# A change to a kernel

A Trainium2 kernel in Tile for eight cores. Each change is traced through the code before it is run; then its result is given, and at the end why.

## The inputs

From the reference program:

~~~python
kernel_name = 'mk_adaln_d1_jaxref_r2_8eb56f'
_drawn_inputs = setup_float32
def setup_float32(seed: int=0):
    np.random.seed(seed)
    _w = jnp.asarray
    def _L0_attn_setup():
        import jax, jax.numpy as jnp
        import numpy as np
        DIM = 512
        EPS = 1e-12
        def _rmsnorm(x, gamma):
            norm = jnp.sqrt(jnp.sum(x * x, axis=-1, keepdims=True))
            scale = jnp.asarray(np.sqrt(x.shape[-1]), x.dtype)
            return x / jnp.maximum(norm, EPS) * scale * gamma
        key = jax.random.key(0)
        k1, k2, k3 = jax.random.split(key, 3)
        b, n, d = (2, 2048, DIM)
        x = jax.random.normal(k1, (b, n, d), dtype=jnp.float32)
        w_qkva = jax.random.normal(k2, (3 * d, d), dtype=jnp.float32) * (1.0 / np.sqrt(d))
        gamma = jnp.ones((d,), dtype=jnp.float32)
        return {'x': x, 'gamma': gamma, 'w_qkva': w_qkva}
    _L0_attn_in = _L0_attn_setup()
    def _L0_ffn_setup():
        import jax, jax.numpy as jnp
        import numpy as np
        K = 2
        CAP_FACTOR = 1.25
        key = jax.random.key(0)
        ks = jax.random.split(key, 6)
        B, T, C, H, E = (8, 1024, 512, 2048, 8)
        return {'x': jax.random.normal(ks[0], (B, T, C), dtype=jnp.float32), 'Wr': jax.random.normal(ks[1], (C, E), dtype=jnp.float32) * 0.02, 'W1': jax.random.normal(ks[2], (E, C, H), dtype=jnp.float32) * 0.02, 'b1': jax.random.normal(ks[3], (E, H), dtype=jnp.float32) * 0.02, 'W2': jax.random.normal(ks[4], (E, H, C), dtype=jnp.float32) * 0.02, 'b2': jax.random.normal(ks[5], (E, C), dtype=jnp.float32) * 0.02}
    _L0_ffn_in = _L0_ffn_setup()
    _L0_c = _w((lambda *s: np.random.randn(*s).astype(np.float32) * 0.05)(4, 512))
    _L0_wmod = _w((lambda *s: np.random.randn(*s).astype(np.float32) * 0.05)(512, 6 * 512) * 512 ** (-0.5))
    _d = {'L0_attn_x': _L0_attn_in['x'], 'L0_attn_gamma': _L0_attn_in['gamma'], 'L0_attn_w_qkva': _L0_attn_in['w_qkva'], 'L0_ffn_Wr': _L0_ffn_in['Wr'], 'L0_ffn_W1': _L0_ffn_in['W1'], 'L0_ffn_b1': _L0_ffn_in['b1'], 'L0_ffn_W2': _L0_ffn_in['W2'], 'L0_ffn_b2': _L0_ffn_in['b2'], 'L0_c': _L0_c, 'L0_wmod': _L0_wmod}
    _x0 = _d['L0_attn_x']
    _d['L0_attn_x'] = jax.random.normal(jax.random.fold_in(jax.random.key(0), 1), (4, 2048, 512), dtype=_x0.dtype)
    del _x0
    return _d
def setup_float32(seed=0):
    import zlib
    import numpy as np
    out = dict(_drawn_inputs(seed))
    spreads = {'L0_attn_gamma': (1.0, 0.2)}
    factors = {'L0_ffn_Wr': 4.154,
     'L0_ffn_W1': 4.39,
     'L0_ffn_b1': 8.0,
     'L0_ffn_W2': 3.63,
     'L0_ffn_b2': 26.619}
    for name, (base, spread) in spreads.items():
        noise = np.random.default_rng([zlib.crc32(name.encode()), seed]).standard_normal(out[name].shape)
        drawn = base * np.exp(spread * noise) if base else spread * noise
        out[name] = jnp.asarray(drawn.astype(out[name].dtype))
    for name, factor in factors.items():
        out[name] = (out[name] * factor).astype(out[name].dtype)
    return out
def setup_inputs():
    return {k: jnp.asarray(v).astype(jnp.bfloat16) for k, v in setup_float32(0).items()}
~~~

## The kernel

This version passes the check below. Parts that the changes do not touch are left out, as marked.

~~~python
import numpy as np
import concourse.bass as bass
from concourse import mybir
F32 = mybir.dt.float32
F16 = mybir.dt.float16
BF16 = mybir.dt.bfloat16
I32 = mybir.dt.int32
ACT = mybir.ActivationFunctionType
ALU = mybir.AluOpType
AX = mybir.AxisListType
NB, T, D, E, H, CAP = 4, 2048, 512, 8, 2048, 320
NC = 8
TL = T // NC
SP = 107
NS = 3 * SP
ALL = ("core_a", "core_b", "hbm")
def input_shard_spec():
    return {
        "L0_attn_x": (None, ALL, None),
        "L0_ffn_W1": (ALL, None, None),
        "L0_ffn_b1": (ALL, None),
        "L0_ffn_W2": (ALL, None, None),
        "L0_ffn_b2": (ALL, None),
    }
def _tables():
    p = np.arange(128)
    t = np.arange(TL)
    f16, f32 = np.float16, np.float32
    r = np.arange(8)
    h128 = np.zeros((128, 128 + 2 * TL), f16)
    h128[:, 0:128] = np.eye(128)
    for j in range(2):
        h128[:, 128 + j * TL : 128 + (j + 1) * TL] = 2 * p[:, None] + j <= t[None, :]
    f128 = np.zeros((128, 128 + 8 + 8 + 3), f32)
    f128[:, 0:128] = np.eye(128)
    f128[:, 128:136] = r * NS - 1.0
    f128[:, 136:144] = -1e-6 * r
    f128[:SP, 144:147] = 3 * np.arange(SP)[:, None] + np.arange(3)[None, :]
    f8 = np.broadcast_to((3 * np.arange(SP)[None, :] + np.arange(3)[:, None]).reshape(1, NS), (8, NS)).astype(f32).copy()
    h8 = np.zeros((8, 17), f16)
    h8[:, 0:8] = r[:, None] < r[None, :]
    h8[:, 8:16] = r[:, None] <= r[None, :]
    h8[:, 16] = 256.0 * r
    core = np.zeros((8, 128, 104), f32)
    for c in range(8):
        m = np.zeros((8, 8), f32)
        m[:, 0:4] = ((r > 0) & (r < c))[:, None]
        m[:, 4:8] = (r < c)[:, None]
        n = np.zeros((4, 8), f32)
        n[:] = (r > 0) & (r >= c)
        core[c, :, 0:64] = m.reshape(64)
        core[c, :, 64:96] = n.reshape(32)
        core[c, :, 96:104] = r < c
    return dict(h128=h128, f128=f128, f8=f8, h8=h8, core=core)
def kernel(tc, ins, outs):
    nc = tc.nc
    V, S, G, PE = nc.vector, nc.scalar, nc.gpsimd, nc.tensor
    out = outs[0]
    x_in, gamma, wqkva = ins["L0_attn_x"], ins["L0_attn_gamma"], ins["L0_attn_w_qkva"]
    wr_in, w1_in, b1_in = ins["L0_ffn_Wr"], ins["L0_ffn_W1"], ins["L0_ffn_b1"]
    w2_in, b2_in, c_in, wmod_in = ins["L0_ffn_W2"], ins["L0_ffn_b2"], ins["L0_c"], ins["L0_wmod"]
    tb = {k: nc.inline_tensor(v, name="tbl_" + k) for k, v in _tables().items()}
    Xd = [nc.dram_tensor(f"xd{b}", [8, 128, 1024], F16) for b in range(NB)]
    Yd = [nc.dram_tensor(f"yd{b}", [8, SP, 3 * D], BF16) for b in range(NB)]
    Od = [nc.dram_tensor(f"od{b}", [8, 128, 1024], BF16) for b in range(NB)]
# ... lines 66 to 69 left out
    ):
        ev = [K.tile([8, 8, 128], F32, name=f"ev{b}") for b in range(NB)]
        incs = [K.tile([8, TL], F16, name=f"inc{b}") for b in range(NB)]
        tots = [K.tile([8, 8], F32, name=f"tots{b}") for b in range(NB)]
        shared = [z[:] for z in ev + incs + tots] + [z[:] for z in Xd + Yd + Od]
        pid = nc.sync.partition_id()
        xt = [K.tile([128, 2, D], BF16, name=f"x{b}") for b in range(NB)]
        def load(name, shape, dt, src, **kw):
            t_ = K.tile(shape, dt, name=name, **kw)
            nc.sync.dma_start(out=t_[:], in_=src)
            return t_
        def loadx(b):
            nc.sync.dma_start(out=xt[b][:], in_=x_in[b].rearrange("(p j) d -> p j d", j=2))
        wraw = K.tile([128, 12, D], BF16, name="wraw", tag="w2")
        wqv = wqkva.rearrange("(m p) d -> p m d", p=128)
        def loadw(g):
            nc.sync.dma_start(out=wraw[:, 4 * g : 4 * g + 4, :], in_=wqv[:, 4 * g : 4 * g + 4, :])
        loadx(0)
        crow = load("crow", [4, D], BF16, c_in[:, :])
        h128 = load("h128", [128, 128 + 2 * TL], F16, tb["h128"][:, :])
        gT0 = load("gT0", [128, 4], BF16, gamma.rearrange("(k p) -> p k", p=128))
        wmv = wmod_in.rearrange("(k p) n -> p k n", p=128)
        wma = K.tile([128, 4, 1024], BF16, name="wma", tag="h1")
        nc.sync.dma_start(out=wma[:], in_=wmv[:, :, 0:1024])
        loadw(2)
        loadw(1)
# ... lines 96 to 98 left out
        wmb = K.tile([128, 4, 2048], BF16, name="wmb", tag="w1")
        nc.sync.dma_start(out=wmb[:], in_=wmv[:, :, 1024:3072])
        coret = K.tile([128, 104], F32, name="coret")
        nc.sync.dma_start(out=coret[:], in_=tb["core"][bass.ds(pid, 1), :, :].rearrange("o p f -> (o p) f"))
        loadx(2)
        wr0 = load("wr0", [128, 4, 8], BF16, wr_in.rearrange("(k p) e -> p k e", p=128))
        f8 = load("f8", [8, NS], F32, tb["f8"][:, :])
        h8 = load("h8", [8, 17], F16, tb["h8"][:, :])
        b1T0 = load("b1T0", [128, 16], BF16, b1_in[0].rearrange("(k p) -> p k", p=128))
        b2T0 = load("b2T0", [128, 4], BF16, b2_in[0].rearrange("(k p) -> p k", p=128))
        loadx(3)
        id16, U = h128[:, 0:128], h128[:, 128:].rearrange("p (j t) -> p j t", j=2)
        ident, rowadd, tie, slotv = f128[:, 0:128], f128[:, 128:136], f128[:, 136:144], f128[0:SP, 144:147]
        cM = coret[:, 0:64].rearrange("p (r i) -> p r i", r=8)
        cN = coret[:, 64:96].rearrange("p (i r) -> p i r", i=4)
        cB = coret[:, 96:104]
        ones32 = K.tile([128, 128], F32, name="ones32")
        zeros = K.tile([128, TL], F32, name="zeros")
        mhalf = K.tile([128, 2], F32, name="mhalf")
        idb = K.tile([128, 128], BF16, name="idb")
        gT = K.tile([128, 4], F32, name="gT")
# ... lines 120 to 122 left out
        scT = K.tile([128, 4, 4], F16, name="scT")
        scB = K.tile([128, 4, 4, 128], F16, name="scB")
        modT = K.tile([128, 24, 4], F32, name="modT")
        Abc = K.tile([128, NB, D], F16, name="Abc")
        Sbc = K.tile([128, NB, D], F16, name="Sbc")
        wT = K.tile([128, 4, 3 * D], F16, name="wT")
        gaT = K.tile([128, 4, 4], F32, name="gaT")
        gbT = K.tile([128, 4, 4], F32, name="gbT")
        gbb = K.tile([128, 4, 4], F32, name="gbb")
        A2s = K.tile([128, 4, 4], F32, name="A2s")
        b1T = K.tile([128, 16], F32, name="b1T")
        b2T = K.tile([128, 4], F32, name="b2T")
        wrf = K.tile([128, 4, NB, 8], F32, name="wrf")
        wx = K.tile([128, 4, NB, 2, 8], F16, name="wx")
        wg = K.tile([128, 4, NB, 2, 8], F16, name="wg")
        wsum = K.tile([128, NB, 8], F32, name="wsum")
        cst = K.tile([128, NB, 8], F32, name="cst")
        x1 = [K.tile([128, 2, D], F32, name=f"x1_{b}") for b in range(NB)]
        st = [dict() for _ in range(NB)]
        def silu_c():
            sig = K.tile([4, D], F32, name="sigc")
            S.activation(sig[:], crow[:], ACT.Sigmoid)
            V.tensor_copy(idb[:], id16)
            sc = K.tile([4, D], F16, name="sc")
            V.tensor_tensor(sc[:], crow[:], sig[:], ALU.mult)
            pt = P.tile([128, 4, 4], F16, name="tpc", tag="sm")
            for k in range(4):
                PE.transpose(pt[:, k, :], sc[:, k * 128 : (k + 1) * 128], id16[0:4, 0:4])
            V.tensor_copy(scT[:], pt[:])
            V.tensor_copy(scB[:], scT[:].unsqueeze(3).to_broadcast([128, 4, 4, 128]))
            V.tensor_copy(gT[:], gT0[:])
        def modbc(b):
            for n in range(2):
                pm = P.tile([128, D], F32, name="pmb", tag="mm", bufs=4)
                for k in range(4):
                    PE.matmul(pm[:], scB[:, k, b, :], wma[:, k, n * D : (n + 1) * D], start=k == 0, stop=k == 3)
                if n == 0:
                    S.copy(Sbc[:, b, :], pm[:])
                else:
                    S.activation(Abc[:, b, :], pm[:], ACT.Identity, bias=ones32[:, 0:1])
        def w_transposes(g):
            for h in range(2):
                pw = P.tile([128, 2, 4, 128], BF16, name="pw", tag="tp")
                for i in range(2):
                    k = 2 * h + i
                    for m in range(4):
                        PE.transpose(pw[:, i, m, :], wraw[:, 4 * g + m, k * 128 : (k + 1) * 128], idb[:])
                for i in range(2):
                    k = 2 * h + i
                    dst, src = wT[:, k, g * D : (g + 1) * D], pw[:, i].rearrange("p m c -> p (m c)")
                    if i:
                        S.activation(dst, src, ACT.Copy, scale=gT[:, k : k + 1])
                    else:
                        V.tensor_scalar(dst, src, gT[:, k : k + 1], None, ALU.mult)
        def mod2():
            pm = P.tile([128, 16, 4], F32, name="pm", tag="sm")
            for m in range(16):
                for k in range(4):
                    PE.matmul(pm[:, m, :], wmb[:, k, m * 128 : (m + 1) * 128], scT[:, k, :], start=k == 0, stop=k == 3)
            S.copy(modT[:, 8:24, :], pm[:])
            yield
            for dst, lo in ((gaT, 8), (gbT, 20)):
                sgn = W.tile([128, 4, 4], F32, name="sgn")
                V.tensor_scalar(sgn[:], modT[:, lo : lo + 4, :], 0.0, 2.0, ALU.is_ge, ALU.mult)
                mag = W.tile([128, 4, 4], F32, name="mag")
                V.scalar_tensor_tensor(mag[:], modT[:, lo : lo + 4, :], -1.0, modT[:, lo : lo + 4, :], ALU.mult, ALU.max)
                V.tensor_scalar(mag[:], mag[:], 0.25, None, ALU.max)
                V.scalar_tensor_tensor(dst[:], sgn[:], -1.0, mag[:], ALU.add, ALU.mult)
            V.tensor_scalar(A2s[:], modT[:, 16:20, :], 1.0, None, ALU.add)
            wr32 = K.tile([128, 4, 8], F32, name="wr32")
            V.tensor_copy(wr32[:], wr0[:])
            bc = [128, 4, NB, 8]
            wrb = wr32[:].unsqueeze(2).to_broadcast(bc)
            V.tensor_tensor(wrf[:], wrb, A2s[:].unsqueeze(3).to_broadcast(bc), ALU.mult)
            V.tensor_copy(wx[:, :, :, 0, :], wrf[:])
            V.tensor_tensor(wx[:, :, :, 1, :], wrf[:], wx[:, :, :, 0, :], ALU.subtract)
            wgf = K.tile(bc, F32, name="wgf")
            V.tensor_tensor(wgf[:], wrf[:], gaT[:].unsqueeze(3).to_broadcast(bc), ALU.mult)
            V.tensor_copy(wg[:, :, :, 0, :], wgf[:])
            V.tensor_tensor(wg[:, :, :, 1, :], wgf[:], wg[:, :, :, 0, :], ALU.subtract)
            wsb = K.tile(bc, F32, name="wsb")
            V.tensor_tensor(wsb[:], wrb, modT[:, 12:16, :].unsqueeze(3).to_broadcast(bc), ALU.mult)
            yield
            pc = P.tile([128, 2, NB, 8], F32, name="pc", tag="sm")
            for n, src in enumerate((wrf, wsb)):
                for k in range(4):
                    PE.matmul(pc[:, n], ones32[:], src[:, k], start=k == 0, stop=k == 3)
            V.tensor_copy(wsum[:], pc[:, 0])
            V.tensor_tensor(cst[:], pc[:, 1], tie.unsqueeze(1).to_broadcast([128, NB, 8]), ALU.add)
            V.tensor_copy(b1T[:], b1T0[:])
            V.tensor_copy(b2T[:], b2T0[:])
            V.tensor_tensor(gbb[:], gbT[:], b2T[:].unsqueeze(2).to_broadcast([128, 4, 4]), ALU.mult)
        def s1(b):
            src = xt[b]
            bs = W.tile([128, 2, 6], F32, name="bs")
            mv = W.tile([128, 2, 2], F32, name="mv")
            for j in range(2):
                V.bn_stats(bs[:, j, :], src[:, j, :])
            for j in range(2):
                V.bn_aggr(mv[:, j, :], bs[:, j, :])
            ve = W.tile([128, 2], F32, name="ve")
            V.tensor_scalar(ve[:], mv[:, :, 1], 1e-5, None, ALU.add)
            rs = W.tile([128, 2], F32, name="rs")
            G.tensor_tensor(rs[:], ve[:], mhalf[:], ALU.pow)
            yield
            nm = W.tile([128, 2], F32, name="nm")
            V.scalar_tensor_tensor(nm[:], mv[:, :, 0], -1.0, rs[:], ALU.mult, ALU.mult)
            h = W.tile([128, 2, D], F16, name="h")
            for j in range(2):
                V.tensor_scalar(h[:, j, :], src[:, j, :], rs[:, j : j + 1], nm[:, j : j + 1], ALU.mult, ALU.add)
            sq = W.tile([128, D], BF16, name="sq", bufs=1)
            n2 = W.tile([128, 2], F32, name="n2")
            for j in range(2):
                V.tensor_tensor(h[:, j, :], h[:, j, :], Abc[:, b, :], ALU.mult)
                V.tensor_tensor(h[:, j, :], h[:, j, :], Sbc[:, b, :], ALU.add)
                S.activation(sq[:], h[:, j, :], ACT.Square, accum_out=n2[:, j : j + 1])
            yield
            nx = W.tile([128, 2], F32, name="nx")
            V.tensor_scalar(nx[:], n2[:], 1e-24, None, ALU.max)
            rn = W.tile([128, 2], F32, name="rn")
            G.tensor_tensor(rn[:], nx[:], mhalf[:], ALU.pow)
            yield
            tp = P.tile([128, 4, 2, 128], F16, name="tp1", tag="tp")
            for j in range(2):
                V.tensor_scalar(h[:, j, :], h[:, j, :], rn[:, j : j + 1], float(np.sqrt(512.0)), ALU.mult, ALU.mult)
                for k in range(4):
                    PE.transpose(tp[:, k, j, :], h[:, j, k * 128 : (k + 1) * 128], id16)
            hn = W.tile([128, 4, TL], F16, name="hn")
            S.copy(hn[:].rearrange("q k (p j) -> q k j p", j=2), tp[:])
            st[b]["hn"] = hn
            yield
        def s1x(b):
            tp = P.tile([128, 4, 2, 128], BF16, name="tpx", tag="tp")
            for j in range(2):
                for k in range(4):
                    PE.transpose(tp[:, k, j, :], xt[b][:, j, k * 128 : (k + 1) * 128], idb[:])
            xT = W.tile([128, 4, 2, 128], BF16, name="xT")
            S.copy(xT[:], tp[:])
            st[b]["xT"] = xT
        def s2(b):
            hn = st[b]["hn"]
            a = W.tile([128, 4, TL], F32, name="a", bufs=1)
            loc = W.tile([128, 4, TL], F16, name="loc")
            pr = W.tile([128, 4, TL], F16, name="pr")
            q = W.tile([128, 4, TL], F16, name="q")
            def mm(dst, m):
                for k in range(4):
                    PE.matmul(dst, wT[:, k, m * 128 : (m + 1) * 128], hn[:, k, :], start=k == 0, stop=k == 3)
            for k in range(4):
                pm = P.tile([128, 2, TL], F32, name="pak", tag="mm", bufs=4)
# ... lines 273 to 278 left out
            for h in range(2):
                pm = P.tile([128, 2, TL], F32, name="pq", tag="mm", bufs=4)
# ... lines 281 to 283 left out
            mk = W.tile([128, 8], F32, name="mk")
            V.tensor_copy(mk[:, 0:4], pr[:, :, TL - 1])
            V.tensor_copy(mk[:, 4:8], loc[:, :, TL - 1])
            pk = P.tile([8, 128], F32, name="pk", tag="sm")
            PE.transpose(pk[:], mk[:], ident)
            msg = W.tile([8, 128], F32, name="msg")
            V.tensor_copy(msg[:], pk[:])
            send(b, 0, ev[b][:], msg[:], repeat="R i c -> S i R c")
            yield
            ql = W.tile([128, 4, TL], F16, name="ql")
            qp = W.tile([128, 4, TL], F16, name="qp")
# ... lines 295 to 298 left out
        def s3(b):
# ... lines 300 to 302 left out
            dga = W.tile([128, 4, 128], F16, name="dga")
            for k in range(4):
                V.tensor_scalar(dga[:, k, :], id16, gaT[:, k, b : b + 1], None, ALU.mult)
            pl = P.tile([128, 2, 16], F32, name="pl", tag="sm")
            px = []
            for j in range(2):
                p_ = P.tile([128, D], F32, name="px", tag="mm", bufs=4)
# ... lines 310 to 315 left out
            ct = P.tile([128, 8, 8], F32, name="ct", tag="sm")
            for r in range(8):
                PE.transpose(ct[:, r, :], ev[b][:, r, :], ident[0:8, 0:8])
            cm = W.tile([128, 8, 8], F32, name="cm")
            V.tensor_tensor(cm[:].rearrange("p i r -> p r i"), ct[:], cM, ALU.mult)
            V.tensor_tensor(cm[:, 0:4], cm[:, 0:4], cN, ALU.add)
            sc9 = W.tile([128, 4, 8], F32, name="sc9")
# ... lines 323 to 325 left out
            gc = W.tile([128, 4], F32, name="gc")
            V.tensor_tensor(gc[:], sc9[:, :, 7], gaT[:, :, b], ALU.mult)
            dgc = W.tile([128, 4, 128], F16, name="dgc")
            for k in range(4):
                V.tensor_scalar(dgc[:, k, :], id16, gc[:, k : k + 1], None, ALU.mult)
            wc = W.tile([128, 4, 8], F16, name="wc")
# ... lines 332 to 343 left out
            bs = W.tile([128, 2, 6], F32, name="bs")
            mv = W.tile([128, 2, 2], F32, name="mv")
# ... lines 346 to 349 left out
            ve = W.tile([128, 2], F32, name="ve")
            V.tensor_scalar(ve[:], mv[:, :, 1], 1e-5, None, ALU.add)
            rs = W.tile([128, 2], F32, name="rs")
            G.tensor_tensor(rs[:], ve[:], mhalf[:], ALU.pow)
            nm = W.tile([128, 2], F32, name="nm")
            V.tensor_scalar(nm[:], mv[:, :, 0], -1.0, None, ALU.mult)
            lr = W.tile([128, 2, 8], F32, name="lr")
# ... lines 357 to 360 left out
            nmr = W.tile([128, 2], F32, name="nmr")
            V.tensor_tensor(nmr[:], nm[:], rs[:], ALU.mult)
            xr = W.tile([128, 2, D], F16, name="xr")
            for j in range(2):
                S.activation(xr[:, j, :], px[j][:], ACT.Identity, bias=nmr[:, j : j + 1], scale=rs[:, j : j + 1])
            l = W.tile([128, 2, 8], F32, name="l")
            for j in range(2):
                V.scalar_tensor_tensor(l[:, j, :], lr[:, j, :], rs[:, j : j + 1], cst[:, b, :], ALU.mult, ALU.add)
            mx = W.tile([128, 2, 8], F32, name="mx")
# ... lines 370 to 373 left out
            sel = K.tile([128, 2, 8], F16, name=f"sel{b}")
            V.tensor_tensor(sel[:], l[:], m2, ALU.is_ge)
            yield
            pi = P.tile([8, TL], F32, name="pi", tag="sm")
            for j in range(2):
                PE.matmul(pi[:], sel[:, j, :], U[:, j, :], start=j == 0, stop=j == 1)
            it = W.tile([8, TL], F16, name="it")
            V.tensor_copy(it[:], pi[:])
            tl = W.tile([8, 1], F32, name="tl")
# ... lines 383 to 389 left out
            oh1 = K.tile([128, 2, 8], F32, name=f"oh1_{b}")
            V.tensor_tensor(oh1[:], l[:], m1, ALU.is_equal)
            d = W.tile([128, 2, 8], F32, name="d")
            V.tensor_tensor(d[:], l[:], m1, ALU.subtract)
            s_ = W.tile([128, 2, 8], F32, name="s_")
            S.activation(s_[:], d[:], ACT.Sigmoid)
            om = W.tile([128, 2, 8], F32, name="om")
            V.tensor_scalar(om[:], s_[:], -1.0, 1.0, ALU.mult, ALU.add)
            V.reciprocal(om[:], om[:])
            ex = W.tile([128, 2, 8], F32, name="ex")
            V.tensor_tensor(ex[:], s_[:], om[:], ALU.mult)
            z = W.tile([128, 2], F32, name="z")
            V.tensor_reduce(z[:], ex[:], AX.X, ALU.add)
            V.reciprocal(z[:], z[:])
            pe_ = K.tile([128, 2, 8], F32, name=f"prob{b}")
# ... lines 405 to 407 left out
        def s4(b):
            inc = incs[b]
            recv(b, 1, inc[:])
            po = P.tile([8, 2], F32, name="po", tag="sm")
            for i in range(2):
                PE.matmul(po[:, i : i + 1], h8[:, 8 * i : 8 * i + 8], inc[:, TL - 1 : TL], start=True, stop=True)
            of = W.tile([8, 2], F32, name="of")
            V.tensor_copy(of[:], po[:])
            g1 = W.tile([8, NS], F32, name="g1", bufs=1)
            V.tensor_scalar(g1[:], f8[:], of[:, 1:2], None, ALU.is_ge)
            oh = W.tile([8, 3, SP], F16, name="ohr")
            V.scalar_tensor_tensor(oh[:].rearrange("p s q -> p (s q)"), f8[:], of[:, 0:1], g1[:], ALU.is_ge, ALU.subtract)
            rh = W.tile([8, 2], F16, name="rh")
# ... lines 421 to 423 left out
            pa = P.tile([SP, 3, 2], F32, name="pa", tag="sm")
            for s in range(3):
                PE.matmul(pa[:, s, :], oh[:, s, :], rh[:], start=True, stop=True)
            thr = W.tile([SP, 3], F32, name="thr")
            V.tensor_tensor(thr[:], slotv, pa[:, :, 0], ALU.subtract)
            bas = W.tile([SP, 3], F32, name="bas")
            V.tensor_copy(bas[:], pa[:, :, 1])
            cnt = W.tile([SP, 3], F32, name="cnt")
            jk = W.tile([SP, TL], BF16, name="jk", bufs=1)
            pb = P.tile([SP, 3, TL], F32, name="pb", tag="mm2", bufs=1) if False else None
            for s in range(3):
                pb = P.tile([SP, TL], F32, name="pb", tag="tp")
                PE.matmul(pb[:], oh[:, s, :], inc[:], start=True, stop=True)
                V.tensor_scalar(jk[:], pb[:], thr[:, s : s + 1], 0.0, ALU.is_le, ALU.add, accum_out=cnt[:, s : s + 1])
            tk = W.tile([SP, 3], F32, name="tk")
            V.tensor_tensor(tk[:], cnt[:], bas[:], ALU.add)
            ix = W.tile([SP, 3], I32, name="ix")
            V.tensor_scalar(ix[:], tk[:], float(T - 1), None, ALU.min)
            recv(b, 3, Xd[b][:])
            xg = W.tile([SP, 3, D], F16, name="xg")
# ... lines 444 to 448 left out
        def s4b(b):
            xg = st[b]["xg"]
            hT = W.tile([128, 4, NS], BF16, name="hT")
            for h in range(2):
                tp = P.tile([128, 2, 324], F16, name="tp3", tag="tp")
# ... lines 454 to 469 left out
        def s5(b):
            hT = st[b]["hT"]
            h1 = K.tile([128, 16, NS], BF16, name="h1", tag="h1")
            for m in range(16):
                ph = P.tile([128, NS], F32, name="ph", tag="mm", bufs=4)
# ... lines 475 to 478 left out
            yT = W.tile([128, 4, NS], BF16, name="yT", bufs=1)
            for c in range(4):
                py = P.tile([128, NS], F32, name="py", tag="mm", bufs=4)
# ... lines 482 to 488 left out
        def s5b(b):
            yT = st[b]["yT"]
            ys = W.tile([SP, 3, D], BF16, name="ys")
            for s in range(3):
                tp = P.tile([SP, 4, 128], BF16, name="tp4", tag="tp")
                for c in range(4):
                    PE.transpose(tp[:, c, :], yT[:, c, s * SP : (s + 1) * SP], idb[:])
                (V.tensor_copy if s == 1 else S.copy)(ys[:, s, :], tp[:].rearrange("p c d -> p (c d)"))
            send(b, 4, Yd[b][:], ys[:].rearrange("p s d -> p (s d)"), repeat="R p f -> S R p f")
            yield
        def s6(b):
            recv(b, 2, tots[b][:])
            om_ = W.tile([8, 8], F32, name="offm")
            V.tensor_tensor(om_[:], tots[b][:], cB[0:8, :], ALU.mult)
            o1 = W.tile([8, 1], F32, name="o1")
            V.tensor_reduce(o1[:], om_[:], AX.X, ALU.add)
            dg8 = W.tile([8, 8], F32, name="dg8")
            V.tensor_scalar(dg8[:], ident[0:8, 0:8], o1[:], None, ALU.mult)
            yield
            pp = P.tile([128, 2, 8], F32, name="pp", tag="sm")
            sel, oh1, prob = st[b]["sel"], st[b]["oh1"], st[b]["prob"]
            for j in range(2):
                for i in range(2):
                    PE.matmul(pp[:, j, :], U[:, i, :].rearrange("q (p j) -> q j p", j=2)[:, j, :], sel[:, i, :], start=i == 0, stop=False)
                PE.matmul(pp[:, j, :], ones32[0:8, :], dg8[:], start=False, stop=True)
            yield
            ke = W.tile([128, 2, 8], F32, name="ke")
            V.tensor_scalar(ke[:], pp[:], float(CAP), None, ALU.is_le)
            ro = W.tile([128, 2, 8], F32, name="ro")
            V.tensor_tensor(ro[:], pp[:], rowadd.unsqueeze(1).to_broadcast([128, 2, 8]), ALU.add)
            mk = W.tile([128, 2, 2, 8], F32, name="mk2")
            V.tensor_tensor(mk[:, 0], oh1[:], ke[:], ALU.mult)
            V.tensor_tensor(mk[:, 1], sel[:], ke[:], ALU.mult)
            V.tensor_tensor(mk[:, 1], mk[:, 1], mk[:, 0], ALU.subtract)
            tmp = W.tile([128, 2, 2, 8], F32, name="tmp2")
            V.tensor_tensor(tmp[:], mk[:], ro[:].unsqueeze(1).to_broadcast([128, 2, 2, 8]), ALU.mult)
            fi = W.tile([128, 2, 2], F32, name="fi")
            V.tensor_reduce(fi[:], tmp[:], AX.X, ALU.add)
            ci = K.tile([128, 2, 2], I32, name=f"ci{b}")
            V.tensor_copy(ci[:], fi[:])
            tmp3 = W.tile([128, 2, 2, 8], F32, name="tmp3")
            V.tensor_tensor(tmp3[:], mk[:], prob[:].unsqueeze(1).to_broadcast([128, 2, 2, 8]), ALU.mult)
            wt = K.tile([128, 2, 2], F32, name=f"wt{b}")
            V.tensor_reduce(wt[:], tmp3[:], AX.X, ALU.add)
            st[b].update(ci=ci, wt=wt)
            yield
        def s7(b):
# ... lines 536 to 538 left out
            ob = W.tile([128, 2, D], BF16, name="ob")
            ygs = []
            for j in range(2):
                yg = W.tile([128, 2, D], BF16, name="yg", tag="yg", bufs=2)
                ygs.append(yg)
                for i in range(2):
                    G.indirect_dma_start(yg[:, i, :], None, yrows, bass.IndirectOffsetOnAxis(ap=ci[:, i, j : j + 1], axis=0))
            yield
            for j in range(2):
                yg = ygs[j]
                V.scalar_tensor_tensor(x1[b][:, j, :], yg[:, 0, :], wt[:, 0, j : j + 1], x1[b][:, j, :], ALU.mult, ALU.add)
                V.scalar_tensor_tensor(ob[:, j, :], yg[:, 1, :], wt[:, 1, j : j + 1], x1[b][:, j, :], ALU.mult, ALU.add)
            send(b, 5, Od[b][:], ob[:].rearrange("p j d -> p (j d)"), repeat="R p f -> S R p f")
            yield
        def s8(b):
            recv(b, 5, Od[b][:])
            nc.sync.dma_start(out=out[b].rearrange("(r p j) d -> r p (j d)", r=8, j=2), in_=Od[b][:])
            yield
# ... lines 557 to 559 left out
        ):
            incv = {}
            def send(b, i, dst, src, **kw):
                incv[b, i] = cc.remote_dma_broadcast_einops(dst, src, remote_sem=cc.sems[6 * b + i], **kw)
            def recv(b, i, dst):
                cc.wait_inc(cc.sems[6 * b + i], incv[b, i], acquire=[dst])
            gens = {}
            fns = dict(s1=s1, s2=s2, s3=s3, s4=s4, s4b=s4b, s5=s5, s5b=s5b, s6=s6, s7=s7, s8=s8)
            def adv(name, n=1):
                if name not in gens:
                    f, b = name.split(".")
                    gens[name] = fns[f](int(b))
                for _ in range(n):
                    if next(gens[name], 1) == 1:
                        return False
                return True
            def full(name):
                while adv(name):
                    pass
            def seq(*items):
                for it in items:
                    if isinstance(it, tuple):
                        adv(*it)
                    elif callable(it):
                        it()
                    else:
                        full(it)
            m2 = mod2()
            adv("s1.0")
            silu_c()
            modbc(0)
            w_transposes(2)
            adv("s1.0")
            w_transposes(1)
            adv("s1.0")
            adv("s1.0")
            w_transposes(0)
            adv("s2.0", 2)
            modbc(1)
            adv("s1.1")
            adv("s2.0", 2)
            s1x(0)
            adv("s1.1")
            adv("s2.0")
            next(m2)
            adv("s1.1")
            adv("s2.0")
            next(m2)
            for _ in m2:
                pass
            w1 = load("w1", [128, 4, H], BF16, w1_in[0].rearrange("(k p) h -> p k h", p=128), tag="w1")
            w2 = load("w2", [128, 16, D], BF16, w2_in[0].rearrange("(k p) c -> p k c", p=128), tag="w2")
            adv("s3.0")
            adv("s1.1")
            modbc(2)
            adv("s3.0")
            adv("s2.1")
            adv("s3.0")
            adv("s2.1")
            adv("s3.0")
            adv("s2.1", 2)
            s1x(1)
            adv("s3.0")
            adv("s1.2")
            adv("s2.1")
            modbc(3)
            adv("s1.2")
            adv("s4.0")
            adv("s2.1")
            adv("s3.1")
            adv("s1.2")
            adv("s4.0")
            adv("s1.2")
            adv("s3.1")
            adv("s2.2")
            adv("s3.1")
            adv("s2.2")
            adv("s3.1")
            adv("s2.2")
            adv("s4b.0")
            def weave(main, start, per, aux):
                n = 0
                aux = list(aux)
                while True:
                    alive = adv(main)
                    n += 1
                    if n >= start and (n - start) % per == 0 and aux:
                        seq((aux.pop(0),))
                    if not alive:
                        break
                for a_ in aux:
                    seq((a_,))
            x_2, x_3 = "s1x.2", "s1x.3"
            fns["s1x"] = lambda b: iter([s1x(b)])
            weave("s5.0", 1, 2, ["s3.1", "s2.2", x_2, "s1.3", "s2.2", "s1.3", "s2.2", "s4.1", "s3.2", "s4.1", "s1.3", "s1.3", "s3.2", "s2.3", "s4b.1", "s2.3"])
            full("s5b.0")
            weave("s5.1", 0, 2, ["s3.2", "s2.3", "s3.2", "s2.3", "s3.2", x_3, "s2.3", "s2.3", "s4.2", "s3.3", "s6.0", "s3.3", "s4.2", "s3.3", "s6.0", "s6.0", "s4b.2"])
            full("s5b.1")
            weave("s5.2", 0, 3, ["s3.3", "s7.0", "s3.3", "s6.1", "s7.0", "s4.3", "s6.1", "s6.1", "s4.3", "s8.0", "s4b.3"])
            full("s5b.2")
            weave("s5.3", 0, 4, ["s6.2", "s6.2", "s6.2", "s7.1", "s7.1", "s6.3", "s6.3", "s6.3", "s8.1"])
            full("s5b.3")
            for nm_ in ["s7.2", "s7.3", "s8.2", "s8.3"]:
                full(nm_)
~~~

## The check

Each version is built for the chip and then run in the instruction-level simulator with its race detector on. The run must end, and the outputs must be finite and agree with the reference within bounds. A version can fail by a data race, a semaphore race, a deadlock, NaN or inf, wrong values, a read of memory that it has not written, or a refusal by the build. The simulator fills memory that was never written with NaN and refuses most reads of bytes that still belong to an earlier tile. Tile gives a tile its slot at its first write; tiles of one tag take their slots in the order in which the code first writes them, while other ready work may be reordered; a deadlock over slots is found when the kernel is built.

## Change 1, to the kernel above

~~~diff
--- before.py
+++ after.py
@@ -1,6 +1,8 @@
 import numpy as np
 import concourse.bass as bass
 from concourse import mybir
+from concourse.libnrt import PhysicalAddress, logical_to_physical_core_id
+from concourse.replica_groups import get_dma_mask_from_physical
 F32 = mybir.dt.float32
 F16 = mybir.dt.float16
 BF16 = mybir.dt.bfloat16
@@ -62,16 +64,16 @@
     tb = {k: nc.inline_tensor(v, name="tbl_" + k) for k, v in _tables().items()}
     Xd = [nc.dram_tensor(f"xd{b}", [8, 128, 1024], F16) for b in range(NB)]
     Yd = [nc.dram_tensor(f"yd{b}", [8, SP, 3 * D], BF16) for b in range(NB)]
-    Od = [nc.dram_tensor(f"od{b}", [8, 128, 1024], BF16) for b in range(NB)]
     with (
         tc.sbuf_pool(name="const", bufs=1) as K,
         tc.sbuf_pool(name="work", bufs=2) as W,
         tc.psum_pool(name="psum", bufs=2) as P,
     ):
-        ev = [K.tile([8, 8, 128], F32, name=f"ev{b}") for b in range(NB)]
+        ev = [K.tile([64, 128], F32, name=f"ev{b}") for b in range(NB)]
         incs = [K.tile([8, TL], F16, name=f"inc{b}") for b in range(NB)]
         tots = [K.tile([8, 8], F32, name=f"tots{b}") for b in range(NB)]
-        shared = [z[:] for z in ev + incs + tots] + [z[:] for z in Xd + Yd + Od]
+        Ob = [K.tile([128, 8, 1024], BF16, name=f"Ob{i}") for i in range(1)]
+        shared = [z[:] for z in ev + incs + tots + Ob] + [z[:] for z in Xd + Yd]
         pid = nc.sync.partition_id()
         xt = [K.tile([128, 2, D], BF16, name=f"x{b}") for b in range(NB)]
         def load(name, shape, dt, src, **kw):
@@ -84,30 +86,31 @@
         wqv = wqkva.rearrange("(m p) d -> p m d", p=128)
         def loadw(g):
             nc.sync.dma_start(out=wraw[:, 4 * g : 4 * g + 4, :], in_=wqv[:, 4 * g : 4 * g + 4, :])
-        loadx(0)
         crow = load("crow", [4, D], BF16, c_in[:, :])
-        h128 = load("h128", [128, 128 + 2 * TL], F16, tb["h128"][:, :])
-        gT0 = load("gT0", [128, 4], BF16, gamma.rearrange("(k p) -> p k", p=128))
+        id16t = load("id16", [128, 128], F16, tb["h128"][:, 0:128])
         wmv = wmod_in.rearrange("(k p) n -> p k n", p=128)
         wma = K.tile([128, 4, 1024], BF16, name="wma", tag="h1")
         nc.sync.dma_start(out=wma[:], in_=wmv[:, :, 0:1024])
+        loadx(0)
         loadw(2)
+        gT0 = load("gT0", [128, 4], BF16, gamma.rearrange("(k p) -> p k", p=128))
         loadw(1)
         loadw(0)
         loadx(1)
         f128 = load("f128", [128, 147], F32, tb["f128"][:, :])
         wmb = K.tile([128, 4, 2048], BF16, name="wmb", tag="w1")
         nc.sync.dma_start(out=wmb[:], in_=wmv[:, :, 1024:3072])
+        wr0 = load("wr0", [128, 4, 8], BF16, wr_in.rearrange("(k p) e -> p k e", p=128))
         coret = K.tile([128, 104], F32, name="coret")
         nc.sync.dma_start(out=coret[:], in_=tb["core"][bass.ds(pid, 1), :, :].rearrange("o p f -> (o p) f"))
         loadx(2)
-        wr0 = load("wr0", [128, 4, 8], BF16, wr_in.rearrange("(k p) e -> p k e", p=128))
+        Ut = load("U", [128, 2 * TL], F16, tb["h128"][:, 128:])
         f8 = load("f8", [8, NS], F32, tb["f8"][:, :])
         h8 = load("h8", [8, 17], F16, tb["h8"][:, :])
         b1T0 = load("b1T0", [128, 16], BF16, b1_in[0].rearrange("(k p) -> p k", p=128))
         b2T0 = load("b2T0", [128, 4], BF16, b2_in[0].rearrange("(k p) -> p k", p=128))
         loadx(3)
-        id16, U = h128[:, 0:128], h128[:, 128:].rearrange("p (j t) -> p j t", j=2)
+        id16, U = id16t[:], Ut[:].rearrange("p (j t) -> p j t", j=2)
         ident, rowadd, tie, slotv = f128[:, 0:128], f128[:, 128:136], f128[:, 136:144], f128[0:SP, 144:147]
         cM = coret[:, 0:64].rearrange("p (r i) -> p r i", r=8)
         cN = coret[:, 64:96].rearrange("p (i r) -> p i r", i=4)
@@ -120,6 +123,8 @@
         G.memset(mhalf[:], -0.5)
         G.memset(ones32[:], 1.0)
         G.memset(zeros[:], 0.0)
+        dz = K.tile([128, 512], BF16, name="dz", tag="dz")
+        V.memset(dz[:], 0.0)
         scT = K.tile([128, 4, 4], F16, name="scT")
         scB = K.tile([128, 4, 4, 128], F16, name="scB")
         modT = K.tile([128, 24, 4], F32, name="modT")
@@ -139,6 +144,10 @@
         cst = K.tile([128, NB, 8], F32, name="cst")
         x1 = [K.tile([128, 2, D], F32, name=f"x1_{b}") for b in range(NB)]
         st = [dict() for _ in range(NB)]
+        def warm(n):
+            pz = P.tile([128, 512], F32, name="pz", tag="mm", bufs=4)
+            for _ in range(n):
+                PE.matmul(pz[:], dz[:, 0:128], dz[:], start=True, stop=True)
         def silu_c():
             sig = K.tile([4, D], F32, name="sigc")
             S.activation(sig[:], crow[:], ACT.Sigmoid)
@@ -181,18 +190,15 @@
                     PE.matmul(pm[:, m, :], wmb[:, k, m * 128 : (m + 1) * 128], scT[:, k, :], start=k == 0, stop=k == 3)
             S.copy(modT[:, 8:24, :], pm[:])
             yield
-            for dst, lo in ((gaT, 8), (gbT, 20)):
-                sgn = W.tile([128, 4, 4], F32, name="sgn")
-                V.tensor_scalar(sgn[:], modT[:, lo : lo + 4, :], 0.0, 2.0, ALU.is_ge, ALU.mult)
-                mag = W.tile([128, 4, 4], F32, name="mag")
-                V.scalar_tensor_tensor(mag[:], modT[:, lo : lo + 4, :], -1.0, modT[:, lo : lo + 4, :], ALU.mult, ALU.max)
-                V.tensor_scalar(mag[:], mag[:], 0.25, None, ALU.max)
-                V.scalar_tensor_tensor(dst[:], sgn[:], -1.0, mag[:], ALU.add, ALU.mult)
+            sgn = W.tile([128, 4, 4], F32, name="sgn")
+            V.tensor_scalar(sgn[:], modT[:, 8:12, :], 0.0, 2.0, ALU.is_ge, ALU.mult)
+            mag = W.tile([128, 4, 4], F32, name="mag")
+            V.scalar_tensor_tensor(mag[:], modT[:, 8:12, :], -1.0, modT[:, 8:12, :], ALU.mult, ALU.max)
+            V.tensor_scalar(mag[:], mag[:], 0.25, None, ALU.max)
+            V.scalar_tensor_tensor(gaT[:], sgn[:], -1.0, mag[:], ALU.add, ALU.mult)
             V.tensor_scalar(A2s[:], modT[:, 16:20, :], 1.0, None, ALU.add)
-            wr32 = K.tile([128, 4, 8], F32, name="wr32")
-            V.tensor_copy(wr32[:], wr0[:])
             bc = [128, 4, NB, 8]
-            wrb = wr32[:].unsqueeze(2).to_broadcast(bc)
+            wrb = wr0[:].unsqueeze(2).to_broadcast(bc)
             V.tensor_tensor(wrf[:], wrb, A2s[:].unsqueeze(3).to_broadcast(bc), ALU.mult)
             V.tensor_copy(wx[:, :, :, 0, :], wrf[:])
             V.tensor_tensor(wx[:, :, :, 1, :], wrf[:], wx[:, :, :, 0, :], ALU.subtract)
@@ -201,17 +207,24 @@
             V.tensor_copy(wg[:, :, :, 0, :], wgf[:])
             V.tensor_tensor(wg[:, :, :, 1, :], wgf[:], wg[:, :, :, 0, :], ALU.subtract)
             wsb = K.tile(bc, F32, name="wsb")
-            V.tensor_tensor(wsb[:], wrb, modT[:, 12:16, :].unsqueeze(3).to_broadcast(bc), ALU.mult)
+            G.tensor_tensor(wsb[:], wrb, modT[:, 12:16, :].unsqueeze(3).to_broadcast(bc), ALU.mult)
+            sgb = W.tile([128, 4, 4], F32, name="sgb")
+            G.tensor_scalar(sgb[:], modT[:, 20:24, :], 0.0, 2.0, ALU.is_ge, ALU.mult)
+            G.tensor_scalar(sgb[:], sgb[:], -1.0, None, ALU.add)
+            mgb = W.tile([128, 4, 4], F32, name="mgb")
+            G.tensor_tensor(mgb[:], sgb[:], modT[:, 20:24, :], ALU.mult)
+            G.tensor_scalar(mgb[:], mgb[:], 0.25, None, ALU.max)
+            G.tensor_tensor(gbT[:], sgb[:], mgb[:], ALU.mult)
+            G.tensor_copy(b1T[:], b1T0[:])
+            G.tensor_copy(b2T[:], b2T0[:])
+            G.tensor_tensor(gbb[:], gbT[:], b2T[:].unsqueeze(2).to_broadcast([128, 4, 4]), ALU.mult)
             yield
             pc = P.tile([128, 2, NB, 8], F32, name="pc", tag="sm")
             for n, src in enumerate((wrf, wsb)):
                 for k in range(4):
                     PE.matmul(pc[:, n], ones32[:], src[:, k], start=k == 0, stop=k == 3)
-            V.tensor_copy(wsum[:], pc[:, 0])
+            S.copy(wsum[:], pc[:, 0])
             V.tensor_tensor(cst[:], pc[:, 1], tie.unsqueeze(1).to_broadcast([128, NB, 8]), ALU.add)
-            V.tensor_copy(b1T[:], b1T0[:])
-            V.tensor_copy(b2T[:], b2T0[:])
-            V.tensor_tensor(gbb[:], gbT[:], b2T[:].unsqueeze(2).to_broadcast([128, 4, 4]), ALU.mult)
         def s1(b):
             src = xt[b]
             bs = W.tile([128, 2, 6], F32, name="bs")
@@ -281,6 +294,7 @@
                 mm(pm[:, 0, :], 2 * h)
                 mm(pm[:, 1, :], 2 * h + 1)
                 S.copy(q[:, 2 * h : 2 * h + 2, :], pm[:])
+            yield
             mk = W.tile([128, 8], F32, name="mk")
             V.tensor_copy(mk[:, 0:4], pr[:, :, TL - 1])
             V.tensor_copy(mk[:, 4:8], loc[:, :, TL - 1])
@@ -288,7 +302,7 @@
             PE.transpose(pk[:], mk[:], ident)
             msg = W.tile([8, 128], F32, name="msg")
             V.tensor_copy(msg[:], pk[:])
-            send(b, 0, ev[b][:], msg[:], repeat="R i c -> S i R c")
+            send(b, 0, ev[b][:], msg[:], repeat="R i c -> S (R i) c")
             yield
             ql = W.tile([128, 4, TL], F16, name="ql")
             qp = W.tile([128, 4, TL], F16, name="qp")
@@ -314,8 +328,7 @@
             yield
             recv(b, 0, ev[b][:])
             ct = P.tile([128, 8, 8], F32, name="ct", tag="sm")
-            for r in range(8):
-                PE.transpose(ct[:, r, :], ev[b][:, r, :], ident[0:8, 0:8])
+            PE.transpose(ct[:].rearrange("p r i -> p (r i)"), ev[b][:], ident[0:64, 0:64])
             cm = W.tile([128, 8, 8], F32, name="cm")
             V.tensor_tensor(cm[:].rearrange("p i r -> p r i"), ct[:], cM, ALU.mult)
             V.tensor_tensor(cm[:, 0:4], cm[:, 0:4], cN, ALU.add)
@@ -358,6 +371,7 @@
             V.tensor_tensor(lr[:], pl[:, :, 0:8], lr[:], ALU.add)
             for j in range(2):
                 V.scalar_tensor_tensor(lr[:, j, :], wsum[:, b, :], nm[:, j : j + 1], lr[:, j, :], ALU.mult, ALU.add)
+            yield
             nmr = W.tile([128, 2], F32, name="nmr")
             V.tensor_tensor(nmr[:], nm[:], rs[:], ALU.mult)
             xr = W.tile([128, 2, D], F16, name="xr")
@@ -548,11 +562,24 @@
                 yg = ygs[j]
                 V.scalar_tensor_tensor(x1[b][:, j, :], yg[:, 0, :], wt[:, 0, j : j + 1], x1[b][:, j, :], ALU.mult, ALU.add)
                 V.scalar_tensor_tensor(ob[:, j, :], yg[:, 1, :], wt[:, 1, j : j + 1], x1[b][:, j, :], ALU.mult, ALU.add)
-            send(b, 5, Od[b][:], ob[:].rearrange("p j d -> p (j d)"), repeat="R p f -> S R p f")
-            yield
+            flat = ob[:].rearrange("p j d -> p (j d)")
+            ow = Ob[0]
+            nc.sync.dma_start(out=out[b, 0:TL].rearrange("(p j) d -> p (j d)", j=2), in_=flat)
+            sem = cc.sems[6 * b + 5]
+            for arm in tc.SwitchCoreId([mybir.EngineType.Pool], n=128):
+                r = arm.logical % 8
+                if r:
+                    to = peer(arm, 0)
+                    cc.remote_dma(ow[:, r, :], flat, remote_sem=sem, pid=to.pnc, routing_id=to.rid, dma_engine_mask=get_dma_mask_from_physical(arm.pa.phys, to.phys))
+                else:
+                    n = sum(get_dma_mask_from_physical(peer(arm, q).phys, arm.pa.phys).bit_count() for q in range(1, 8))
+                    cc.wait_inc(sem, n, acquire=[ow[:]])
+            yield
+        def peer(arm, r):
+            log = arm.logical - arm.logical % 8 + r
+            return PhysicalAddress.from_phys(logical_to_physical_core_id(log, arm.node_id_4), node_id=arm.node_id_4)
         def s8(b):
-            recv(b, 5, Od[b][:])
-            nc.sync.dma_start(out=out[b].rearrange("(r p j) d -> r p (j d)", r=8, j=2), in_=Od[b][:])
+            nc.sync.dma_start(out=out[b, TL:].rearrange("(r p j) d -> p r (j d)", r=7, j=2), in_=Ob[0][:, 1:8, :])
             yield
         with (
             tc.collective(replica_groups=[list(range(8))], shared_outs=shared, sems=6 * NB) as cc,
@@ -585,79 +612,45 @@
                     else:
                         full(it)
             m2 = mod2()
+            fns["s1x"] = lambda b: iter([s1x(b)])
+            fns["m2"] = lambda b: m2
+            fns["mb"] = lambda b: iter([modbc(b)])
+            warm(12)
+            silu_c()
+            V.memset(Ob[0][:, 1:8, :], 0.0)
             adv("s1.0")
-            silu_c()
             modbc(0)
+            adv("s1.0")
             w_transposes(2)
             adv("s1.0")
+            adv("s1.0")
             w_transposes(1)
-            adv("s1.0")
-            adv("s1.0")
+            seq("s1x.0", ("s2.0", 4))
             w_transposes(0)
-            adv("s2.0", 2)
-            modbc(1)
-            adv("s1.1")
-            adv("s2.0", 2)
-            s1x(0)
-            adv("s1.1")
-            adv("s2.0")
-            next(m2)
-            adv("s1.1")
-            adv("s2.0")
-            next(m2)
-            for _ in m2:
-                pass
+            for it in ["s2.0", "s1.1", "s2.0", "m2.0", "s2.0", "mb.1", "m2.0", "m2.0", "s3.0", "s1.1"]:
+                adv(it)
             w1 = load("w1", [128, 4, H], BF16, w1_in[0].rearrange("(k p) h -> p k h", p=128), tag="w1")
             w2 = load("w2", [128, 16, D], BF16, w2_in[0].rearrange("(k p) c -> p k c", p=128), tag="w2")
-            adv("s3.0")
-            adv("s1.1")
-            modbc(2)
-            adv("s3.0")
-            adv("s2.1")
-            adv("s3.0")
-            adv("s2.1")
-            adv("s3.0")
-            adv("s2.1", 2)
-            s1x(1)
-            adv("s3.0")
-            adv("s1.2")
-            adv("s2.1")
-            modbc(3)
-            adv("s1.2")
-            adv("s4.0")
-            adv("s2.1")
-            adv("s3.1")
-            adv("s1.2")
-            adv("s4.0")
-            adv("s1.2")
-            adv("s3.1")
-            adv("s2.2")
-            adv("s3.1")
-            adv("s2.2")
-            adv("s3.1")
-            adv("s2.2")
-            adv("s4b.0")
-            def weave(main, start, per, aux):
-                n = 0
-                aux = list(aux)
-                while True:
-                    alive = adv(main)
-                    n += 1
-                    if n >= start and (n - start) % per == 0 and aux:
-                        seq((aux.pop(0),))
-                    if not alive:
-                        break
-                for a_ in aux:
-                    seq((a_,))
-            x_2, x_3 = "s1x.2", "s1x.3"
-            fns["s1x"] = lambda b: iter([s1x(b)])
-            weave("s5.0", 1, 2, ["s3.1", "s2.2", x_2, "s1.3", "s2.2", "s1.3", "s2.2", "s4.1", "s3.2", "s4.1", "s1.3", "s1.3", "s3.2", "s2.3", "s4b.1", "s2.3"])
-            full("s5b.0")
-            weave("s5.1", 0, 2, ["s3.2", "s2.3", "s3.2", "s2.3", "s3.2", x_3, "s2.3", "s2.3", "s4.2", "s3.3", "s6.0", "s3.3", "s4.2", "s3.3", "s6.0", "s6.0", "s4b.2"])
-            full("s5b.1")
-            weave("s5.2", 0, 3, ["s3.3", "s7.0", "s3.3", "s6.1", "s7.0", "s4.3", "s6.1", "s6.1", "s4.3", "s8.0", "s4b.3"])
-            full("s5b.2")
-            weave("s5.3", 0, 4, ["s6.2", "s6.2", "s6.2", "s7.1", "s7.1", "s6.3", "s6.3", "s6.3", "s8.1"])
-            full("s5b.3")
-            for nm_ in ["s7.2", "s7.3", "s8.2", "s8.3"]:
-                full(nm_)
+            def run(txt):
+                for it in txt.split():
+                    adv(it)
+            run("s3.0 s1.1 s1.1 s3.0 s2.1 s3.0 s2.1 s3.0 s2.1 s2.1 s2.1 mb.2 s1x.1 s1.2 s2.1 s2.1 s3.0 s1.2")
+            run("s4.0 s3.1 s1.2 s4.0 s1.2 s3.1 s2.2 s3.1 s2.2 s3.1 s2.2 s3.1 s2.2 s4b.0")
+            def weave(main, n, txt):
+                aux = txt.split()
+                at = [round(i * n / len(aux)) for i in range(len(aux))]
+                step = 0
+                while adv(main):
+                    step += 1
+                    while at and at[0] <= step:
+                        at.pop(0)
+                        adv(aux.pop(0))
+                for it in aux:
+                    adv(it)
+            weave("s5.0", 31, "s2.2 s1x.2 s2.2 mb.3 s1.3 s2.2 s3.1 s1.3 s4.1 s1.3 s3.2 s4.1 s1.3 s3.2 s2.3 s3.2 s2.3 s3.2 s2.3 s3.2 s2.3 s4b.1")
+            weave("s5.1", 31, "s2.3 s5b.0 s1x.3 s2.3 s2.3 s3.2 s6.0 s6.0 s6.0 s3.3 s4.2 s3.3 s4.2 s3.3 s3.3 s7.0 s3.3 s3.3 s4b.2 s7.0")
+            weave("s5.2", 31, "s6.1 s5b.1 s8.0 s6.1 s6.1 s4.3 s4.3 s7.1 s4b.3 s7.1")
+            weave("s5.3", 31, "s6.2 s5b.2 s8.1 s6.2 s6.2 s6.3 s6.3 s6.3 s7.2 s7.2")
+            run("s5b.3 s8.2 s7.3 s7.3 s8.3")
+            for name in list(gens):
+                assert not adv(name), name
~~~

### Trace

1. The diff in order.
 - Imports: two helpers for physical core ids and DMA masks.
 - `Od` (four DRAM buffers) goes; `ev` becomes `[64, 128]`; one SBUF buffer `Ob[0]` `[128, 8, 1024]` BF16 joins `shared`.
 - Loads: `h128` splits into `id16t` and `Ut`; `loadx(0)`, `gT0` and `wr0` move.
 - `dz` and `warm(n)`: matmuls into a `pz` tile of tag `mm`.
 - `mod2`: `gbT`, `gbb`, `b1T`, `b2T`, `wsb` go to GpSimd; `wr32` goes; `wsum` goes to ScalarE.
 - `s2`: a `yield` before `mk`, and the message is sent as `(R i) c`. `s3`: one transpose for eight, and a `yield`.
 - `s7`/`s8`: peers write slot r of core 0's `Ob`; core 0 waits on `sems[6 * b + 5]`; `s8` reads `Ob`.
 - Schedule: rewritten. `modbc(1..3)` become `mb.1`, `mb.2`, `mb.3`, and `weave` takes a step count.

2. Space. `ev` held 8·128·4 = 4096 B per partition, four times, 16 KiB; now 512 B four times, 2 KiB. `Ob` adds 8·1024·2 = 16 KiB. `id16t` and `Ut` equal the old `h128`. `dz` adds 1 KiB and `wr32` frees 128 B. Growth is about 3 KiB, and the total cannot be formed from the printed lines.

3. Names and first writes. `id16 = id16t[:]` is loaded before `silu_c`. `Ut` loads columns 128 onward, 2·TL wide, and `U` rearranges it as before. `dz` is memset before `warm(12)` reads it. `pz` is written with `start=True, stop=True` and read by nobody. These close on the printed writes.

4. `mod2` on GpSimd. `modT`, `wr0`, `b1T0`, `b2T0` and the other operands of these GpSimd instructions are `K` or `W` tiles in SBUF, so no PSUM operand reaches GpSimd, which the Trainium skill's PSUM page forbids. Arithmetic: `sgb` = 2·(x≥0) − 1, `mgb` = max(sgb·x, 0.25), `gbT` = sgb·mgb; the old form took max(−x, x), the same value. `pc[:, 0]` is read by ScalarE, which may read PSUM. Values hold.

5. `ev`. A sender's eight message rows land at rows 8R..8R+7. The transpose of `[64, 128]` against `ident[0:64, 0:64]` gives `[128, 64]`, column 8r+i, which is `ct[p, r, i]`. The old loop gave the same layout. The output is 256 B per partition, inside one bank. Closed.

6. `Ob` unwritten bytes. On cores with r ≠ 0 nobody fills `Ob`, yet `s8` reads slots 1..7. `V.memset(Ob[0][:, 1:8, :], 0.0)` writes exactly these, so there is no unwritten read. On core 0 slots 1..7 come from peers 1..7, while rows 0..TL−1 come from its own `flat`.

7. Does one `Ob` serve four batches? Core 0's `s8.0` reads `Ob[0][:, 1:8, :]`; core 1's `s7.1` writes `Ob[0][:, 1, :]` on core 0. The printed order is "s6.1 s5b.1 s8.0 ... s7.1". What core 1's `s7.1` plainly needs from core 0 is batch 1's `Yd`, sent in `s5b.1`, which stands before `s8.0` and does not depend on it. Semaphore `sems[11]` counts arrivals at core 0, not the end of `s8.0`'s read. Nothing printed returns a credit to core 1. This is a likely data race between cores, unless the collective's machinery adds a handshake that is not shown.

8. Tag `h1`, pool `K` with bufs=1. `wma = K.tile([128, 4, 1024], BF16, name="wma", tag="h1")` and `h1 = K.tile([128, 16, NS], BF16, name="h1", tag="h1")` share one slot. `modbc(b)` reads `wma`: `PE.matmul(pm[:], scB[:, k, b, :], wma[:, k, n * D : (n + 1) * D], ...)`. In the old order `modbc(3)` ran before `s5.0`. Now `mb.3` is inside `weave("s5.0", 31, "s2.2 s1x.2 s2.2 mb.3 ...")`. At which step does it fall?

9. The list has 22 items. `at[i] = round(i·31/22)`: 0, 1, 3, 4, 6, and so on, ending with round(29.59) = 30. Step 1: `s5.0` advances, then `s2.2` and `s1x.2`. Step 2: `s5.0` only. Step 3: `s5.0`, then `s2.2`. Step 4: `s5.0`, then `mb.3`. So `s5.0` has advanced four times before the code emits the last reads of `wma`.

10. Can the scheduler simply hoist `mb.3` ahead of the first write of `h1`? Its operands, `scB` and `wma`, are ready early and do not depend on `h1`. The first write of `h1` must wait until `wma` is released, after `mb.3`'s matmuls. Hoisting would resolve that alone, so the PSUM tag decides. `pmb` has `tag="mm", bufs=4`, and so has `ph` in `s5`; first writes of a tag keep code order.

11. Order on tag `mm` from the start of `s5.0`. The bodies at lines 475-478 are left out; the loop is `for m in range(16)`, with four hidden lines after the `ph` tile. That fits the k loop, its matmul, the evacuation into `h1` and a yield, so one `ph` per advance.
 Before the weave `s2.2` has been advanced four times (the four "s2.2" in the second `run`). By the `("s2.0", 4)` and `w_transposes(0)` pattern its fifth advance, at step 1, makes the two `pq` tiles. The order is ph0, pq0, pq1, ph1, ph2, ph3, then `pmb` n=0 and n=1 of `mb.3`.

12. Slots by hand. ph0, pq0, pq1, ph1 take the four slots. `S.copy(q[...], pm[:])` empties pq0 and pq1, so ph2 and ph3 take their places. Now ph0 to ph3 hold all four. Each is freed only when its values go into `h1`.
 `h1`'s slot belongs to `wma` until `mb.3`'s matmuls have read it. `mb.3`'s first matmul needs a slot of `mm`, and its turn comes after ph3. The cycle is `pmb` → a free `mm` slot → the evacuation of a `ph` → `h1`'s slot → release of `wma` → `pmb`. Reordering other work frees none of the four.

13. Does `mb.1` or `mb.2` do the same? Both are emitted before `weave("s5.0", ...)`, so they precede every `ph`. `wmb`/`w1` and `wraw`/`w2`: the loads of `w1` and `w2` come after the third `m2.0` and after `w_transposes(0)`, so the readers of the old tiles come first in code. The cycle is peculiar to `mb.3`.

14. Weighing. The slot cycle of steps 8 to 12 does not depend on timing and is found while the kernel is being scheduled, before any simulation. The `Ob` reuse of step 7 would be met only in a run, and is second. The remaining doubt is the hidden yield position in `s5`: a split that left fewer than four `ph` tiles ahead of `pmb` would break the cycle and leave the race. The forecast is a deadlock over slots at the build.

Verdict before the run: it deadlocks (chance of passing: 5 in 100).

### Result

The version deadlocked.

~~~text
concourse.bass_interp.DeadlockException: Deadlock detected!
Tile h1_1090 (needed by I-1096, InstActivation from kernel.py::491) is waiting for a slot of tag 'h1' (without tag= or offset=, a tile's tag is its name) of pool 'const' (bufs=1); all of that tag's slots are held by wma_127.
Tile ph_1134 (needed by I-1135, InstMatmult from kernel.py::490) is waiting for a slot of tag 'mm' of pool 'psum' (bufs=4); all of that tag's slots are held by ph_1091, ph_1128, pq_1097, pq_1107.
If the tiles on a line above must be live at the same time, raise bufs= for their tag or give some of them another tag.
Core 0, ins I-1106, InstTensorCopy from kernel.py::296 deadlocked waiting for instruction I-1096, InstActivation from kernel.py::491 to start in instruction I-1106
Core 0, ins I-1116, InstTensorCopy from kernel.py::296 deadlocked waiting for instruction I-1106, InstTensorCopy from kernel.py::296 to start in instruction I-1116
Core 0, ins I-1127, InstTensorCopy from kernel.py::273 deadlocked waiting for instruction I-1116, InstTensorCopy from kernel.py::296 to start in instruction I-1127
Core 0, ins I-1133, InstActivation from kernel.py::491 deadlocked waiting for instruction I-1127, InstTensorCopy from kernel.py::273 to start in instruction I-1133
Core 0, ins I-1136, InstMatmult from kernel.py::490 deadlocked waiting for instruction I-1135, InstMatmult from kernel.py::490 to start in instruction I-1136
Core 0, ins I-1137, InstMatmult from kernel.py::490 deadlocked waiting for instruction I-1136, InstMatmult from kernel.py::490 to start in instruction I-1137
Core 0, ins I-1139, InstActivation from kernel.py::491 deadlocked waiting for instruction I-1138, InstMatmult from kernel.py::490 to complete in instruction I-1139
Core 0, ins I-1139, InstActivation from kernel.py::491 deadlocked waiting for instruction I-1133, InstActivation from kernel.py::491 to start in instruction I-1139
Core 0, ins I-1144, InstMatmult from kernel.py::302 deadlocked waiting for instruction I-113
~~~

## Trying a fix

Steps 8 to 12 found it: `h1_1090` waits for `wma_127`, with `ph_1091`, `ph_1128`, `pq_1097`, `pq_1107` holding `mm` and `ph_1134` waiting. `mb.3` must precede `s5.0`. Step 7's unprotected `Ob` reuse needs core 0's read ordered before its next `Yd` send.

~~~diff
--- before.py
+++ after.py
@@ -504,4 +504,6 @@
             yT = st[b]["yT"]
             ys = W.tile([SP, 3, D], BF16, name="ys")
+            V.memset(Ob[0][0:SP, 1, 0:1], 0.0)
+            V.tensor_copy(ys[:, 0, 0:1], Ob[0][0:SP, 1, 0:1])
             for s in range(3):
                 tp = P.tile([SP, 4, 128], BF16, name="tp4", tag="tp")
@@ -636,5 +638,5 @@
                     adv(it)
             run("s3.0 s1.1 s1.1 s3.0 s2.1 s3.0 s2.1 s3.0 s2.1 s2.1 s2.1 mb.2 s1x.1 s1.2 s2.1 s2.1 s3.0 s1.2")
-            run("s4.0 s3.1 s1.2 s4.0 s1.2 s3.1 s2.2 s3.1 s2.2 s3.1 s2.2 s3.1 s2.2 s4b.0")
+            run("s4.0 s3.1 s1.2 s4.0 s1.2 s3.1 s2.2 s3.1 s2.2 s3.1 s2.2 s3.1 s2.2 s4b.0 mb.3")
             def weave(main, n, txt):
                 aux = txt.split()
@@ -648,9 +650,9 @@
                 for it in aux:
                     adv(it)
-            weave("s5.0", 31, "s2.2 s1x.2 s2.2 mb.3 s1.3 s2.2 s3.1 s1.3 s4.1 s1.3 s3.2 s4.1 s1.3 s3.2 s2.3 s3.2 s2.3 s3.2 s2.3 s3.2 s2.3 s4b.1")
+            weave("s5.0", 31, "s2.2 s1x.2 s2.2 s1.3 s2.2 s3.1 s1.3 s4.1 s1.3 s3.2 s4.1 s1.3 s3.2 s2.3 s3.2 s2.3 s3.2 s2.3 s3.2 s2.3 s4b.1")
             weave("s5.1", 31, "s2.3 s5b.0 s1x.3 s2.3 s2.3 s3.2 s6.0 s6.0 s6.0 s3.3 s4.2 s3.3 s4.2 s3.3 s3.3 s7.0 s3.3 s3.3 s4b.2 s7.0")
-            weave("s5.2", 31, "s6.1 s5b.1 s8.0 s6.1 s6.1 s4.3 s4.3 s7.1 s4b.3 s7.1")
-            weave("s5.3", 31, "s6.2 s5b.2 s8.1 s6.2 s6.2 s6.3 s6.3 s6.3 s7.2 s7.2")
-            run("s5b.3 s8.2 s7.3 s7.3 s8.3")
+            weave("s5.2", 31, "s6.1 s8.0 s5b.1 s6.1 s6.1 s4.3 s4.3 s7.1 s4b.3 s7.1")
+            weave("s5.3", 31, "s6.2 s8.1 s5b.2 s6.2 s6.2 s6.3 s6.3 s6.3 s7.2 s7.2")
+            run("s8.2 s5b.3 s7.3 s7.3 s8.3")
             for name in list(gens):
                 assert not adv(name), name
~~~

The last readers of `wma` now stand before every `ph`. Each `s5b` overwrites one column of `Ob` after the preceding `s8` has read it, and carries that order through `ys` into the `Yd` send that every peer's `s7` needs. No tile is added. The risks are a cross-core wait cycle through the new order, or a slot fault in left-out lines. Both seem less likely than a pass. Chance of passing: 72 in 100.

The patched version passed the check.

The run confirms that the deadlock is gone; the patched version was not run on a chip. Moving `mb.3` cures it. The added `Yd` order was not tested alone, and no run showed the race of step 7. It rests on a guess that left-out `s7` lines wait for `Yd`. "after the preceding `s8` has read it" is false for `s5b.0`: only the opening memset precedes it.

## Why change 1 failed

Three rules decide the case: a tag's tiles are first written in code order, a one-slot tag holds one tile at a time, and ScalarE here keeps the `pq` copies behind the blocked write of `h1`. Before the change `modbc(3)` stood ahead of `weave("s5.0", ...)`, so every read of `wma` came before `h1` and before every `ph`.

Step 12 has the two `pq` tiles emptied. The message says otherwise: of the two copies at kernel.py::296, I-1106 waits for the start of I-1096, the first write of `h1`, which stands ahead of it on ScalarE, and I-1116 waits for the start of I-1106. By the hunk header `@@ -281,6 +294,7 @@` that line is the copy into `q`. Neither `pq` is emptied, so two `ph` and two `pq` fill the tag, and the `pmb` tiles come behind the third `ph`. The cycle is `mb.3` → an `mm` slot → the `pq` copies → I-1096 → `h1`'s slot → `wma` → `mb.3`.

On a chip. The build stops while the instructions are being ordered, so no program exists and nothing reaches a chip.

The trace in hindsight. The forecast was right; steps 8 to 11 decided it.

Step 12 is false in "`S.copy(q[...], pm[:])` empties pq0 and pq1, so ph2 and ph3 take their places" and in "Now ph0 to ph3 hold all four": the holders are two `ph` and two `pq`.

Step 14 is false in "fewer than four `ph` tiles ahead of `pmb` would break the cycle". Two `ph` with two unemptied `pq` already fill the tag.

Steps 11 and 12 guessed at left-out `s5` lines. The order of the tiles' numbers in the message agrees with one `ph` per advance there.

The `Ob` reuse of step 7 was never run without the added order. The patched version passed with it, which does not show whether the race was real.

To carry over. When work that reads a tile is moved later, check whether a one-slot tag hands that tile's bytes to a successor first written earlier in code, and whether the moved work also needs slots of a tag which that successor's producers already fill. Count as held any slot whose evacuation is ordered behind the blocked write, as the `S.copy` calls were here.
